# A change to a kernel

A Trainium2 kernel in raw Bass. Each change is traced through the code before it is run; then its result is given, and at the end why.

## The inputs

From the reference program:

~~~python
kernel_name = 'mk_pixart_seq_d4_seqx_r8_2be6e0'
~~~

The reference program's inputs, by name, type and shape:

~~~text
x: float32 [8, 56, 128]
ctx_1024: float32 [8, 1500, 128]
cond_1024: float32 [8, 128]
L0_xcond_Wq: float32 [128, 128]
L0_xcond_bq: float32 [128]
L0_xcond_Wkv: float32 [128, 256]
L0_xcond_bkv: float32 [256]
L0_xcond_Wp: float32 [128, 128]
L0_xcond_bp: float32 [128]
L0_xcond_Wss_q: float32 [128, 256]
L0_xcond_bss_q: float32 [256]
L0_xcond_Wss_kv: float32 [128, 256]
L0_xcond_bss_kv: float32 [256]
L1_xcond_ln_gamma: float32 [128]
L1_xcond_ln_beta: float32 [128]
L1_xcond_Wq: float32 [128, 128]
L1_xcond_Wk: float32 [128, 128]
L1_xcond_Wv: float32 [128, 128]
L1_xcond_router_W: float32 [384, 3]
L1_xcond_router_b: float32 [3]
L1_xcond_e_w1: float32 [3, 384, 256]
L1_xcond_e_b1: float32 [3, 256]
L1_xcond_e_w2: float32 [3, 256, 128]
L1_xcond_e_b2: float32 [3, 128]
L1_xcond_gate_w1: float32 [384, 128]
L1_xcond_gate_b1: float32 [128]
L1_xcond_gate_w2: float32 [128, 128]
L1_xcond_gate_b2: float32 [128]
L1_xcond_out_w: float32 [128, 128]
L1_xcond_out_b: float32 [128]
L2_xcond_W_mod: float32 [128, 768]
L2_xcond_b_mod: float32 [768]
L2_xcond_W_qkv: float32 [128, 384]
L2_xcond_b_qkv: float32 [384]
L2_xcond_W_proj: float32 [128, 128]
L2_xcond_b_proj: float32 [128]
L2_xcond_W_qc: float32 [128, 128]
L2_xcond_b_qc: float32 [128]
L2_xcond_W_kvc: float32 [128, 256]
L2_xcond_b_kvc: float32 [256]
L2_xcond_W_cproj: float32 [128, 128]
L2_xcond_b_cproj: float32 [128]
L2_xcond_W_mlp1: float32 [128, 512]
L2_xcond_b_mlp1: float32 [512]
L2_xcond_W_mlp2: float32 [512, 128]
L2_xcond_b_mlp2: float32 [128]
L3_xcond_adaln_w: float32 [128, 768]
L3_xcond_adaln_b: float32 [768]
L3_xcond_qkv_w: float32 [128, 384]
L3_xcond_qkv_b: float32 [384]
L3_xcond_sa_proj_w: float32 [128, 128]
L3_xcond_sa_proj_b: float32 [128]
L3_xcond_q_w: float32 [128, 128]
L3_xcond_q_b: float32 [128]
L3_xcond_kv_w: float32 [128, 256]
L3_xcond_kv_b: float32 [256]
L3_xcond_ca_proj_w: float32 [128, 128]
L3_xcond_ca_proj_b: float32 [128]
L3_xcond_fc1_w: float32 [128, 512]
L3_xcond_fc1_b: float32 [512]
L3_xcond_fc2_w: float32 [512, 128]
L3_xcond_fc2_b: float32 [128]
~~~

## The kernel

This version passes the check below. Parts that the changes do not touch are left out, as marked.

~~~python
from contextlib import ExitStack
import concourse.bass as bass
import numpy as np
from concourse import mybir
F32 = mybir.dt.float32
BF16 = mybir.dt.bfloat16
ALU = mybir.AluOpType
ACT = mybir.ActivationFunctionType
AX = mybir.AxisListType
B, LQ, D = 8, 56, 128
S = 1500
NH, HD = 16, 8
NT = B * LQ
NC = 12
CK = S // NC
KB = 500
NJ = S // KB
CJ = KB // CK
HQ = NH * LQ
HALF = HQ // 2
GROUPS = [(3 * g, 3) for g in range(4)] + [(12, 2), (14, 2)]
# ... lines 22 to 28 stand in the diff
FIRST_ROW = 2
OW = HD + 1
GW = 32
ONE = 24
MLP = 4 * D
TWO_ONES = float(np.array([0x3F803F80], np.uint32).view(np.float32)[0])
# ... lines 35 to 62 left out
MODS_L0 = slice(0, 4)
MODS_LATER = slice(4, 16)
SCALES_L0 = slice(0, 2)
SCALES_LATER = slice(4, 8)
MOD = {m[0]: n for n, m in enumerate(MODS)}
# ... lines 68 to 84 left out
HEAD_OF = [2 * (p % PAIRS) + p // 64 for p in range(D)]
FEATURE_AT = [HD * HEAD_OF[p] + (p // PAIRS) % HD for p in range(D)]
# ... lines 87 to 89 left out
GELU_IN = 0.7978845608028654
GELU_CUBE = 0.044715
REPLICA = 16 * len(SLOTS)
# ... lines 93 to 100 stand in the diff
class Ticks:
    def __init__(self, sem, names):
        assert len(set(names)) == len(names), [n for n in names if names.count(n) > 1]
        self.sem, self.names, self.at = sem, names, 0
    def done(self, ins, name):
        assert self.names[self.at] == name, (self.names[self.at], name)
        self.at += 1
        return ins.then_inc(self.sem, 1)
    def after(self, name):
        return self.names.index(name) + 1
class Periods:
    def __init__(self, sem, steps):
        self.sem, self.names, self.leads = sem, [n for n, _ in steps], [d for _, d in steps]
        assert len(set(self.names)) == len(self.names)
        self.at = 0
    def start(self, eng, batches):
        self.has = {d: batches.get(d) is not None for d in (-1, 0, 1, 2)}
        self.at = 0
        if not any(self.has[d] for d in self.leads):
            self.at = len(self.names)
    def done(self, ins, name):
# ... lines 122 to 125 left out
        self.at = i + 1
# ... lines 127 to 129 left out
        return ins.then_inc(self.sem, step)
    def end(self):
        assert self.at in (0, len(self.names)), (self.at, self.names)
# ... lines 133 to 135 left out
    def after(self, name, n):
        return n * len(self.names) + self.place(name, 0)
def wait_steps(eng, n, *steps):
    last = {}
    for plan, name, d in steps:
        last[plan] = max(last.get(plan, -9999), plan.place(name, d))
    for plan, at in last.items():
        eng.wait_ge(plan.sem, n * len(plan.names) + at)
# ... lines 144 to 150 left out
def later_periods(body, eng, after_first=None):
# ... lines 152 to 163 left out
def pixart_program(nc, ctx_nat, ctx_T, x_T, cond_T, weights, vectors, identity, out):
    ctx = ExitStack()
    with ctx:
        def sb(name, shape, dt=F32):
            return ctx.enter_context(nc.sbuf_tensor(name, shape, dt))
        def pb(name, shape):
            return ctx.enter_context(nc.psum_tensor(name, shape, F32))
        def sem(name):
            return ctx.enter_context(nc.semaphore(name))
# ... lines 173 to 180 left out
        mean_mat = sb("mean_mat", [D, D])
        nat_sb = sb("nat_sb", [D, 2, NC, D])
        ctx_mv = sb("ctx_mv", [CK, B, NC, 2])
        bn_tmp = sb("bn_tmp", [CK, NC, 6])
        norm_now = sb("norm_now", [CK, 3, NC])
        bf16_ones = sb("bf16_ones", [2, 1])
        hat_sb = sb("hat_sb", [CK, NC, D])
        ctxT_sb = sb("ctxT_sb", [D, S])
# ... lines 189 to 195 stand in the diff
        own_maxb = sb("own_maxb", [D, PAIRS, B], BF16)
        own_maxparts = sb("own_maxparts", [D, 2, PAIRS, B])
# ... lines 198 to 200 left out
        val_sb = sb("val_sb", [CK, 2, NC, len(GROUPS) * GW])
        prob_sb = sb("prob_sb", [D, PROBS, HQ])
        fold_sb = sb("fold_sb", [D, 64])
        max_sb = sb("max_sb", [D, PAIRS, NJ])
        max1 = sb("max1", [D, PAIRS])
        maxb = sb("maxb", [D, PAIRS], BF16)
        maxparts = sb("maxparts", [D, PAIRS, 2])
# ... lines 208 to 217 left out
        score_ps = pb("score_ps", [D, 2, 2, 512])
# ... lines 219 to 224 left out
        def vec(name, j=0, half=False):
            at = V_AT[name] + j
            return (vec_half if half else vec_sb)[:, at:at + 1]
        part_flat = part_sb[:, :, :].rearrange("p a k -> p (a k)").bitcast(F32)
# ... lines 229 to 232 left out
        def scratch(i):
            return (key_sb[:, :] if i < 3 else prob_flat)[:, (i % 3) * NT:(i % 3 + 1) * NT]
# ... lines 235 to 243 stand in the diff
            return ap.rearrange("p (b q) -> p b q", q=LQ)
        def mod(name):
            return mod_sb[:, MOD[name], :].unsqueeze(2).broadcast_to([D, B, LQ])
        x_t, xc_t, xh_t, q_t, k_t, o_t = (T(i) for i in range(6))
        tok_var = sb("tok_var", [TOK, 4])
        tok_rstd = sb("tok_rstd", [TOK, 4])
# ... lines 250 to 255 stand in the diff
        logit = (q_t, k_t, o_t)
        hidden = [T(9), T(10), T(11), T(13), scratch(0), scratch(1)]
        curve = [T(8), T(14), scratch(2), scratch(3), scratch(4), scratch(5)]
        def settle(eng):
            eng.sem_inc(settled, 1)
        def slot_rows(slot):
            return slice(FIRST_ROW + slot, FIRST_ROW + slot + 15 * ROW_STEP + 1, ROW_STEP)
        def load_context(sp, to, n, loaded):
            sp.dma_start(to[0:NAT_SPLIT, :, :], ctx_nat[n, 0:NAT_SPLIT]).then_inc(loaded, 16)
            sp.dma_start(to[NAT_SPLIT:CK, :, :], ctx_nat[n, NAT_SPLIT:CK]).then_inc(loaded, 16)
        def stack_queries(sp, ready, stacked):
            for part in range(3):
                ready(sp, part)
                for slot, (_, qpart) in enumerate(SLOTS):
                    if qpart == part:
                        sp.dma_start(qstack[slot_rows(slot), 0:PAIRS * B * QB]
                                     .rearrange("r (p k) -> r p k", p=PAIRS),
                                     qpart_sb[:, part, :, :, :].rearrange("r b e q -> r (b e q)"))\
                            .then_inc(stacked, 16)
        def stack_keys(sp, src, part, u, cols, stacked):
            for slot, (kpart, _) in enumerate(SLOTS):
                if kpart == part:
                    sp.dma_start(kstack[slot_rows(slot), u, :, cols], src[:, part, cols])\
                        .then_inc(stacked, 16)
        class Heads:
            def __init__(self, tag, wkey, wval, bkey, bval, hat, modulated=False):
# ... lines 282 to 288 stand in the diff
                    beside = {1: ["OT", *T3], 2: ["OTT", "K0"], 3: mm[0:3], 4: ["K1", *mm[3:5]], 5: mm[5:8],
                              6: mm[8:11], 7: ["K2", *mm[11:13]], 8: mm[13:16], 9: mm[16:19], 10: mm[19:22],
                              11: mm[22:24]}
                else:
                    beside = {1: ["K0", "OT"], 2: ["OTT"], 3: ["K1", *mm[0:2]], 4: mm[2:5], 5: ["K2", *mm[5:8]],
                              6: mm[8:11], 7: mm[11:14], 8: mm[14:16], 9: mm[16:19], 10: mm[19:21], 11: mm[21:24]}
                pe = []
                for c in range(NC):
                    more = beside.get(c, [])
                    pe += [f"S{c}", *more[:-1]] + ([f"PV{c // 2 - 1}"] if c and c % 2 == 0 else []) + more[-1:]
                pe += [f"PV{NPV - 1}", "V0", "V1", "MTa", "MTb", "V2"]
                act = []
                for c in range(NC):
                    act += [f"E{c}", *(T3 if c == 1 else [])]
                    for j in J:
                        if f"K{j}" in beside.get(c, []):
                            act += [f"k0.{j}", f"K{j}"]
                act += ["V0", "V1", "shift1", "V2"]
                dve = ["O", "sum0", "sum1", "norm0", "norm1", "OTT", *mm, "maxall", "maxb", "part0", "part1", "shift0"]
                pool = (["deps", "dpow", "norm", "hat0", "hat1", "hat2"] if hat else []) + [f"{s}{j}" for j in J for s in ("rest", "k1.", "k2.")]
                LEAD = {"S": 0, "P": 0, "E": 0, "O": -1, "s": -1, "n": -1, "T": 2, "K": 2, "V": 2, "k": 2, "h": 2, "r": 2, "d": 2}
# ... lines 310 to 314 left out
                def context(eng, n):
                    mine = of_context[eng]
                    return n in mine if isinstance(mine, tuple) else n[0] in mine
                self.context = context
                self.plans = {}
                for eng, order in self.orders.items():
                    for which in (False, True):
                        steps = [(n, lead(n)) for n in order if context(eng, n) == which]
                        kind = "context" if which else "attention"
# ... lines 324 to 330 stand in the diff
                for j in J:
                    self.reader |= {f"T{j}": ("act", f"T{j}"), f"K{j}": ("act", f"K{j}"), f"V{j}": ("act", f"V{j}")}
                for m in mm:
# ... lines 334 to 344 left out
            def context_T(self, u):
                return ctxT_sb[:, :] if self.hat else nat_sb[:, u, :, :].rearrange("p c k -> p (c k)")[:, 0:S]
            def at(self, eng, name, d=0):
                return self.plans[eng, self.context(eng, name)], name, d
            def after(self, eng, name, n):
                plan = self.at(eng, name)[0]
                return plan.sem, plan.after(name, n)
            def done(self, eng, ins, name):
                self.at(eng, name)[0].done(ins, name)
# ... lines 354 to 360 left out
            def run(self, eng, engine, emit, prev, cur, nxt, far, third=None):
                batches = {-1: prev, 0: cur, 1: nxt, 2: far}
                first = not nxt and far
# ... lines 364 to 373 left out
                for name in self.orders[eng]:
                    if self.at(eng, name)[0] in plans and batches[self.lead(name)] and \
                            (third is None or name[0] in ("T", "kK", "V")[third]):
                        emit(name, batches[self.lead(name)], prev, cur, nxt)
# ... lines 378 to 380 left out
            def pe_step(self, pe):
                def emit(name, batch, prev, cur, nxt):
                    n, u, half = batch
                    free = self.ring_read(name) if name in self.bank else []
                    ps = ring_ps[:, self.bank[name], :] if name in self.bank else None
                    if name[0] == "T":
                        wait_steps(pe, n, self.at("pool", f"hat{name[1:]}"), *free)
                        j = int(name[1:])
                        for c in range(CJ):
                            last = pe.transpose(ps[:, c * CK:(c + 1) * CK], hat_sb[:, j * CJ + c, :],
                                                ident[0:CK, 0:CK])
                    elif name[0] == "K":
                        j = int(name[1:])
                        if self.loaded and j == 0:
                            pe.wait_ge(self.loaded[u], 16 * (half + 1))
                        wait_steps(pe, n, *([self.at("act", f"T{j}")] if self.hat else []), *free)
                        last = pe.matmul(ps[:, 0:KB], self.wkey, self.context_T(u)[:, j * KB:(j + 1) * KB],
                                         start=True, stop=True)
                    elif name[0] == "V":
                        j = int(name[1:])
                        wait_steps(pe, n, *free)
                        for c in range(CJ):
                            k0 = (j * CJ + c) * CK
                            last = pe.matmul(ps[0:CK, c * D:(c + 1) * D], self.context_T(u)[:, k0:k0 + CK], self.wval,
                                             start=True, stop=True)
                    elif name[0:2] == "MT":
                        wait_steps(pe, n, self.at("dve", "part1"), *free)
                        for i in range(4):
                            last = pe.transpose(ps[0:2, i * D:(i + 1) * D],
# ... lines 410 to 417 stand in the diff
                        last = pe.matmul(ps[:, 0:KB], queries(p, n, D), kstack[:, u, p, j * KB:(j + 1) * KB],
                                         start=True, stop=True)
                    elif name[0] == "S":
# ... lines 421 to 424 left out
                        elif prev:
                            need.append(self.at("act", f"E{NC - 2 + c}", -1))
# ... lines 427 to 433 stand in the diff
                        wait_steps(pe, n, self.at("act", f"E{2 * k + 1}"),
                                   *([self.at("act", "V2")] if k == 0 else []),
                                   *([self.at("dve", "O", -1)] if k == 0 and prev else []))
                        def attend(c, g, tile, at):
                            h0, nh = GROUPS[g]
                            return pe.matmul(oacc_ps[tile * GW:(tile + 1) * GW, at:at + nh * LQ],
                                             val_sb[0:CK, u, c, g * GW:(g + 1) * GW],
                                             prob_sb[0:CK, c % PROBS, h0 * LQ:(h0 + nh) * LQ],
                                             start=(c == 0 and g < 4), stop=(c >= NC - 2), skip_group_check=True)
# ... lines 443 to 448 left out
                    elif name == "OT":
                        wait_steps(pe, n, self.at("dve", "O"), *free)
                        settle(pe)
# ... lines 452 to 457 left out
                    elif name == "OTT":
                        wait_steps(pe, n, self.at("dve", "norm1"), *free)
                        settle(pe)
# ... lines 461 to 463 left out
            def act_step(self, act):
                def emit(name, batch, prev, cur, nxt):
                    n, u, half = batch
                    ps = ring_ps[:, self.bank[name], :] if name in self.bank else None
                    if name[0] == "T":
                        j = int(name[1:])
                        act.wait_ge(*self.after("pe", name, n))
                        settle(act)
                        src, dst = ps[:, 0:KB], ctxT_sb[:, j * KB:(j + 1) * KB]
                        if self.modulated:
                            ins = act.activation(dst, src, ACT.Identity,
                                                 bias=mod_sb[:, MOD["L0.shift_kv"], bass.ds(n, 1)],
                                                 scale=mod_sb[:, MOD["L0.scale_kv"], bass.ds(n, 1)])
                        else:
                            ins = act.copy(dst, src)
                    elif name[0] in "kK":
                        j = int(name[-1])
# ... lines 481 to 489 stand in the diff
                        ins = act.activation(dst, src, ACT.Identity, bias=self.bkey)
                    elif name[0] == "V":
                        j = int(name[1:])
                        act.wait_ge(*self.after("pe", name, n))
                        src = ps[0:CK, :].rearrange("p (c k) -> p c k", c=CJ)
                        dst = val_sb[0:CK, u, j * CJ:(j + 1) * CJ, :].rearrange("p c (g k) -> p c g k", k=GW)
                        act.copy(dst[:, :, 0:4, 0:24], src[:, :, 0:96].rearrange("p c (g k) -> p c g k", k=24))
                        ins = act.copy(dst[:, :, 4:6, 0:16], src[:, :, 96:128].rearrange("p c (g k) -> p c g k", k=16))
                    elif name[0] == "E":
                        c = int(name[1:])
                        need = [self.at("pe", f"S{c}")]
                        if c < PROBS and prev:
                            need.append(self.at("pe", f"PV{(NC - PROBS + c) // 2}", -1))
# ... lines 503 to 505 left out
                        dst = prob_sb[0:CK, c % PROBS, :].rearrange("p (h q) -> p h q", h=2)
                        ins = act.activation(dst, score_ps[0:CK, c % 2, :, 0:HALF], ACT.Exp)
                    else:
                        act.wait_ge(*self.after("pe", "MTb", n))
                        settle(act)
                        ins = act.copy(*self.shift(1, n))
                    self.done("act", ins, name)
                return emit
            def shift(self, half, n):
                rows = ring_ps[0:2, self.bank[("MTa", "MTb")[half]], :].rearrange("r (p k) -> r p k", p=4)[:, :, 0:QB]
                dst = qstack[SHIFT_ROW:SHIFT_ROW + 2, 0:PAIRS * B * QB].rearrange("r (p k) -> r p k", p=PAIRS)
                return dst[:, 4 * half:4 * half + 4, bass.ds(n * QB, QB)], rows
            def dve_step(self, dve):
                def view(base, off, dims):
                    return bass.AP(tensor=base.tensor, offset=base.offset + off, ap=[list(base.ap[0])] + dims)
                def emit(name, batch, prev, cur, nxt):
                    n, u, half = batch
                    ps_ot = ring_ps[0:LQ, self.bank["OT"], :]
                    if name[0] == "M":
                        j, p = (int(t) for t in name[1:].split("."))
                        dve.wait_ge(*self.after("pe", name, n))
                        ins = dve.tensor_reduce(max_sb[:, p, j:j + 1], ring_ps[:, self.bank[name], 0:KB], AX.X, ALU.max)
                    elif name == "maxall":
                        dve.wait_ge(*self.after("dve", self.mm[-1], n))
                        ins = dve.tensor_reduce(max1[:, :], max_sb[:, :, :], AX.X, ALU.max)
                    elif name == "maxb":
                        dve.wait_ge(*self.after("dve", "maxall", n))
                        ins = dve.tensor_scalar(maxb[:, :], max1[:, :], -1.0, None, ALU.mult)
                    elif name == "part0":
                        dve.wait_ge(*self.after("dve", "maxb", n))
                        ins = dve.tensor_copy(maxparts[:, :, 0], maxb[:, :])
                    elif name == "part1":
                        ins = dve.scalar_tensor_tensor(maxparts[:, :, 1], max1[:, :], -1.0, maxb[:, :],
                                                       ALU.mult, ALU.subtract)
                    elif name == "shift0":
                        dve.wait_ge(*self.after("pe", "MTa", n))
                        ins = dve.tensor_copy(*self.shift(0, n))
                    elif name == "O":
                        dve.wait_ge(*self.after("pe", f"PV{NPV - 1}", n))
                        ins = dve.tensor_copy(o_sb[:, :], oacc_ps[:, 0:5 * LQ])
                    elif name == "sum0":
                        dve.wait_ge(*self.after("pe", "OT", n))
                        ins = dve.reciprocal(view(osum_r[:, :], 0, [[1, 3], [3, 4]]),
                                             view(ps_ot, ONE, [[128, 3], [GW, 4]]))
                    elif name == "sum1":
                        ins = dve.reciprocal(view(osum_r[:, :], 12, [[1, 2], [2, 2]]),
                                             view(ps_ot, 384 + ONE, [[64, 2], [GW, 2]]))
                    elif name == "norm0":
                        dve.wait_ge(*self.after("dve", "sum1", n))
                        ins = dve.tensor_tensor(view(on_sb[:, :], 0, [[8, 3], [24, 4], [1, 8]]),
                                                view(ps_ot, 0, [[136, 3], [GW, 4], [1, 8]]),
                                                view(osum_r[:, :], 0, [[1, 3], [3, 4], [0, 8]]), ALU.mult)
                    elif name == "norm1":
                        ins = dve.tensor_tensor(view(on_sb[:, :], 96, [[8, 2], [16, 2], [1, 8]]),
                                                view(ps_ot, 384, [[72, 2], [GW, 2], [1, 8]]),
                                                view(osum_r[:, :], 12, [[1, 2], [2, 2], [0, 8]]), ALU.mult)
                    elif name == "OTT":
                        dve.wait_ge(*self.after("pe", "OTT", n))
                        ins = dve.tensor_scalar(by_batch(o_t)[:, n, :], ring_ps[:, self.bank["OTT"], 0:LQ], self.bval,
                                                None, ALU.add)
                    self.done("dve", ins, name)
                return emit
            def pool_step(self, pool):
                def emit(name, batch, prev, cur, nxt):
                    n, u, half = batch
                    if name == "deps":
                        if nxt:
                            pool.wait_ge(*self.after("pool", f"hat{NJ - 1}", n - 1))
                        pool.wait_ge(stats_kept, STATS_AT[n] + 1 if self.modulated and isinstance(n, int) else B)
                        settle(pool)
                        ins = pool.tensor_tensor(norm_now[:, 2, :], ctx_mv[:, n, :, 1],
                                                 eps_keys[:, 0 if self.modulated else 1, :], ALU.add)
                    elif name == "dpow":
                        pool.wait_ge(*self.after("pool", "deps", n))
# ... lines 580 to 586 stand in the diff
                            pool.wait_ge(*self.after("pool", "norm", n))
                            pool.wait_ge(self.nat_loaded[u], NAT_DMAS * (half + 1))
                            if nxt:
                                pool.wait_ge(*self.after("pe", f"T{NJ - 1}", n - 1))
# ... lines 591 to 597 stand in the diff
                        rest = key_sb[:, cols]
                        if name[0] == "r":
                            pool.wait_ge(*self.after("act", f"K{j}", n))
                            ins = pool.tensor_tensor(rest, rest, part_sb[:, 0, cols], ALU.subtract)
                        elif name[1] == "1":
                            pool.wait_ge(*self.after("pool", f"rest{j}", n))
                            settle(pool)
                            ins = pool.tensor_copy(part_sb[:, 1, cols], rest)
                        else:
                            pool.wait_ge(*self.after("pool", f"k1.{j}", n))
                            ins = pool.tensor_tensor(part_sb[:, 2, cols], rest, part_sb[:, 1, cols], ALU.subtract)
                    self.done("pool", ins, name)
# ... lines 610 to 614 left out
            def clear_rows(self, pool, own_scores):
                pool.wait_ge(own_scores, B)
                pool.wait_ge(*self.after("pool", f"k2.{NJ - 1}", 0))
                pool.memset(qstack[SHIFT_ROW:SHIFT_ROW + 2, :].bitcast(F32), 0.0).then_inc(self.rows_clear, 1)
# ... lines 619 to 626 left out
            def sync_batch(self, sp, before, this):
                n, u, half = this
                last = isinstance(n, int) and n == B - 1
                if before and not last:
                    if self.hat:
                        sp.wait_ge(*self.after("pool", f"hat{NJ - 1}", before[0]))
                        self.load_nat(sp, n + 1, 1 - u)
# ... lines 634 to 644 stand in the diff
                    self.load_nat(sp, 1, 1)
                else:
                    self.load_T(sp, 0, 0)
# ... lines 648 to 655 left out
        class Own:
# ... lines 657 to 662 left out
            def tensor(self, pe, x_ready, meanwhile, meanwhile_read):
                s = self.s
                x_ready(pe)
                for b in range(B):
                    last = pe.matmul(score_ps[0:LQ, 0, b // 4, (b % 4) * D:(b % 4 + 1) * D], by_batch(xh_t)[:, b, :],
# ... lines 668 to 673 left out
                pe.wait_ge(s["queries_stacked"], REPLICA)
                pe.wait_ge(s["keys_stacked"], REPLICA)
                for k in range(B // 2):
                    pe.wait_ge(s["maxima"], k + 1)
                    for i in range(2):
                        n = 2 * k + i
                        for p in range(PAIRS):
                            last = pe.matmul(score_ps[:, k % 2, i, p * LQ:(p + 1) * LQ], queries(p, n, D),
                                             kstack[:, 1, p, n * LQ:(n + 1) * LQ], start=True, stop=True)
# ... lines 683 to 687 left out
                def scores(n, r):
                    for p in range(PAIRS):
                        at = (p % 4) * 2 * LQ
                        last = pe.matmul(score_ps[:, r, p // 4, at:at + 2 * LQ], kstack[:, 1, p, n * LQ:n * LQ + D],
# ... lines 692 to 717 left out
            def scalar(self, act, meanwhile):
# ... lines 719 to 730 left out
                with act.Fori(0, B // 2) as i:
                    for r in range(2):
                        act.wait_ge(s["scores"], 2 * i + r + 1)
                        act.wait_ge(s["attended"], 2 * i + r + 1)
                        act.activation(prob_sb[0:LQ, r, :].rearrange("p (h q) -> p h q", h=2),
                                       score_ps[0:LQ, r, :, 0:HALF], ACT.Exp).then_inc(s["probs"], 1)
            def vector(self, dve):
# ... lines 738 to 744 left out
                dve.tensor_scalar(own_maxb[:, :, :], own_max[:, :, :], -1.0, None, ALU.mult).then_inc(s["maxima"], 1)
                dve.wait_ge(s["maxima"], B // 2 + 3)
                dve.tensor_copy(own_maxparts[:, 0, :, :], own_maxb[:, :, :])
                dve.scalar_tensor_tensor(own_maxparts[:, 1, :, :], own_max[:, :, :], -1.0, own_maxb[:, :, :], ALU.mult,
                                         ALU.subtract).then_inc(s["max_parts"], 1)
                with dve.Fori(0, B // 2) as i:
# ... lines 751 to 754 left out
                    dve.tensor_tensor(own_out[:, :, :].rearrange("q r (h k) -> q r h k", k=HD), ps[:, :, :, 0:HD],
                                      own_rec[:, :, :].unsqueeze(3).broadcast_to([LQ, 2, NH, HD]),
                                      ALU.mult).then_inc(s["normed"], 1)
                    dve.wait_ge(s["turned"], i + 1)
                    dve.tensor_scalar(o_t[:, bass.ds(i * 2 * LQ, 2 * LQ)], ring_ps[:, 1, 0:2 * LQ], self.bval, None,
                                      ALU.add).then_inc(s["finished"], 1)
            def gpsimd(self, pool, rows_free, earlier):
# ... lines 762 to 766 left out
                pool.memset(qstack[SHIFT_ROW:SHIFT_ROW + 2, :].bitcast(F32), 0.0).then_inc(s["rows_clear"], 1)
# ... lines 768 to 780 left out
        class Evidence:
            def __init__(self):
                self.pe = Periods(sem("ev_pe_done"), [("PT0", 0), ("PT1", 0), ("S", 1), ("U", 0)])
# ... lines 784 to 795 left out
            def tensor(self, pe, before):
                P, A, V, G = self.pe, self.act, self.dve, self.pool
                before(pe)
                def body(cur, nxt):
                    P.start(pe, {0: cur, 1: nxt})
                    if cur:
                        n, u, half = cur
                        pe.wait_ge(V.sem, V.after("rec", n))
                        settle(pe)
                        for i in range(2):
                            for c in range(6):
                                k0 = (6 * i + c) * CK
# ... lines 808 to 810 left out
                    if nxt:
                        n, u, half = nxt
                        pe.wait_ge(self.loaded[u], 16 * (half + 1))
# ... lines 814 to 818 left out
                    if cur:
                        n, u, half = cur
                        pe.wait_ge(A.sem, A.after("PT1", n))
                        pe.wait_ge(self.nat_loaded[u], NAT_DMAS * (half + 1))
# ... lines 823 to 829 left out
            def scalar(self, act):
                P, A, V = self.pe, self.act, self.dve
                def body(cur, nxt):
                    A.start(act, {0: cur, 1: nxt})
                    if cur:
                        n, u, half = cur
# ... lines 836 to 839 left out
                    if nxt:
                        n, u, half = nxt
# ... lines 842 to 846 left out
            def vector(self, dve):
                P, A, V = self.pe, self.act, self.dve
                def body(cur, nxt):
                    V.start(dve, {0: cur, 1: nxt})
                    if cur:
                        n, u, half = cur
                        dve.wait_ge(A.sem, A.after("E", n))
                        V.done(dve.reciprocal(s_rec[:, :], s_sum[:, u, :]), "rec")
                    if nxt:
                        n, u, half = nxt
                        dve.wait_ge(P.sem, P.after("S", n))
                        V.done(dve.tensor_reduce(s_max[:, u, :], self.scores(), AX.XY, ALU.max, negate=True), "max")
                    if cur:
                        n, u, half = cur
# ... lines 861 to 867 left out
            def gpsimd(self, pool, before):
                P, G = self.pe, self.pool
                before(pool)
                def body(cur, nxt):
                    G.start(pool, {0: cur, 1: nxt})
                    if nxt:
                        n, u, half = nxt
                        if cur:
                            pool.wait_ge(P.sem, P.after("S", cur[0]))
# ... lines 877 to 880 left out
            def sync(self, sp):
# ... lines 882 to 885 left out
                def body(cur, nxt):
                    if not cur or isinstance(cur[0], int) and cur[0] >= B - 2:
                        return
                    n, u, half = cur
                    sp.wait_ge(P.sem, P.after("S", n))
# ... lines 891 to 894 left out
        class Dense:
# ... lines 896 to 965 left out
            def to_blocks(self, act):
                for part in range(3):
                    act.wait_ge(self.dve.sem, self.dve.after(f"q.{'012'[part]}"))
                    for e in range(2):
                        half = slice(64 * e, 64 * e + 64)
# ... lines 971 to 1035 left out
        def own_dve(d, dve, l):
# ... lines 1037 to 1039 left out
            d.step(dve, dve.tensor_scalar(q_t, d.ps("own.q"), vec(NAMES[l]["qkv_b"], 0), HD ** -0.5, ALU.add, ALU.mult),
# ... lines 1041 to 1043 left out
            d.step(dve, dve.tensor_scalar(k_t, d.ps("own.k"), vec(NAMES[l]["qkv_b"], 1), None, ALU.add), "own.k")
# ... lines 1045 to 1054 left out
        def last_output(att):
            if isinstance(att, Own):
                return att.s["finished"], B // 2 + 1
            if isinstance(att, Heads):
                return att.after("dve", "OTT", B - 1)
            return att.dve.sem, att.dve.after("U", B - 1)
        def ready(d, name):
            return lambda eng, part="": eng.wait_ge(d.dve.sem, d.dve.after(f"{name}{part}"))
        def queries_ready(d):
            return lambda eng, part: eng.wait_ge(d.act.sem, d.act.after(f"b{part}1"))
# ... lines 1065 to 1074 stand in the diff
        STATS_AT = {n: n for n in range(B)}
        def stats_buffer(n):
            at = W_AT["L1_Wq"][0] + (n - 2) % 5 * NC * D
            spare = tok[0:CK, 7:11, :].rearrange("p a k -> p (a k)")[:, 0:NC * D] if n == 6 else                 w_sb[0:CK, at:at + NC * D]
            return spare.rearrange("p (c k) -> p c k", k=D)
        loaded_cond = sem("condition_loaded")
        loaded_early = sem("constants_loaded")
# ... lines 1082 to 1089 left out
        def _(sp):
            sp.dma_start(x_t, x_T).then_inc(loaded_x, 16)
            a0.load_nat(sp, 0, 0)
            sp.wait_ge(loaded_early, 32)
            a0.load_nat(sp, 1, 1)
# ... lines 1095 to 1107 stand in the diff
            sp.dma_start(w_sb[:, w1:W_L3], weights[:, w1:W_L3]).then_inc(loaded_w1, 16)
            sp.wait_ge(*a0.after("pe", f"S{NC - 1}", B - 1))
            evi.sync(sp)
# ... lines 1111 to 1118 left out
            sp.wait_ge(*a2.after("pe", f"S{NC - 1}", B - 1))
# ... lines 1120 to 1128 left out
            sp.wait_ge(stored, 16)
        @block.gpsimd
        def _(pool):
# ... lines 1132 to 1149 stand in the diff
            d1.ln_pool(pool, "ln")
            evi.gpsimd(pool, ready(d1, "qk"))
            own2.gpsimd(pool, lambda eng: eng.wait_ge(*last_output(evi)),
# ... lines 1153 to 1158 left out
            own3.gpsimd(pool, lambda eng: eng.wait_ge(*a2.after("pe", f"S{NC - 1}", B - 1)),
                        lambda eng: eng.wait_ge(*a2.after("pool", f"k2.{NJ - 1}", B - 1)))
# ... lines 1161 to 1168 left out
        def _(pe):
            pe.wait_ge(consts_ready, CONSTS)
            d = d0
            def modulations(which, step):
                for i, (_, name, _, j) in enumerate(MODS[which]):
                    last = pe.matmul(d0.ps(step)[:, i * B:(i + 1) * B], w(name, 0, j * D, D), cond_silu[:, :],
                                     start=True, stop=True)
                d0.pe.done(last, step)
            def first_modulations():
# ... lines 1178 to 1185 stand in the diff
            d.product(pe, "q", [(w("L0_Wq"), xh_t)])
            a0.first_context("pe", pe, 1)
            a0.first_context("pe", pe, 2)
# ... lines 1189 to 1253 left out
        def _(act):
# ... lines 1255 to 1257 left out
            act.dma_start(vec_sb[:, :], vectors).then_inc(loaded_early, 16)
            act.dma_start(ident[:, :], identity).then_inc(loaded_early, 16)
# ... lines 1260 to 1263 left out
            act.wait_ge(consts_ready, CONSTS)
            def fill(to, source, scale):
                return act.activation(to, source.broadcast_to([to.shape[0], to.shape[1]]), ACT.Copy, scale=scale)
# ... lines 1267 to 1272 stand in the diff
            a0.first_context("act", act, 1)
# ... lines 1274 to 1282 stand in the diff
            act.wait_ge(d.dve.sem, d.dve.after("gu"))
            d.act.done(act.activation(T(12), T(8), ACT.Tanh, scale=0.5), "gt")
# ... lines 1285 to 1288 left out
            d.act.done(act.activation(T(12), d.ps("g2"), ACT.Tanh, scale=0.25, bias=vec("L1_gate_b2", 0, half=True)),
                       "gt2")
            for i, (e, r) in enumerate(H):
# ... lines 1292 to 1309 left out
        def _(dve):
# ... lines 1311 to 1316 left out
            def statistics(n):
# ... lines 1318 to 1322 left out
                buffer = stats_buffer(n) if n >= 2 else nat_sb[0:CK, n, :, :]
                if k:
                    dve.wait_ge(stats_kept, k)
                for c in range(NC):
# ... lines 1327 to 1329 left out
                for c in range(NC):
# ... lines 1331 to 1345 left out
            def after_variances():
                dve.wait_ge(loaded_early, 32)
                d.step(dve, dve.tensor_scalar(vec_half[:, :], vec_sb[:, :], 0.5, None, ALU.mult), "half")
# ... lines 1349 to 1480 left out
~~~

## The check

Each version is built for the chip and then run in the instruction-level simulator with its race detector on. The run must end, and the outputs must be finite and agree with the reference within bounds. A version can fail by a data race, a semaphore race, a deadlock, NaN or inf, wrong values, a read of memory that it has not written, or a refusal by the build. The simulator fills memory that was never written with NaN and refuses most reads of bytes that still belong to an earlier tile.

## Change 1, to the kernel above

~~~diff
--- before.py
+++ after.py
@@ -22,7 +22,6 @@
 PAIRS = NH // 2
 NPV = NC // 2
 PROBS = 4
-KPAD = 4
 SLOTS = [(0, 0), (0, 1), (0, 2), (1, 0), (1, 1), (2, 0)]
 ROW_STEP = len(SLOTS) + 1
 SHIFT_ROW = 0
@@ -93,8 +92,8 @@
 QB = 2 * LQ
 TOK = NT // 4
 KEPT = 4
-CONSTS = 6
-BUFFERS = 3
+CONSTS = 7
+BUFFERS = 2
 VALUES = 3
 NAT_DMAS = 32
 NAT_SPLIT = 112
@@ -189,7 +188,7 @@
         key_sb = sb("key_sb", [D, S])
         part_sb = sb("part_sb", [D, 3, S], BF16)
         qpart_sb = sb("qpart_sb", [D, 3, B, 2, LQ], BF16)
-        kstack_all = sb("kstack", [D, 2, PAIRS * S + KPAD], BF16)
+        kstack = sb("kstack", [D, 2, PAIRS, S], BF16)
         qstack = sb("qstack", [D, PAIRS * B * QB + 16], BF16)
         own_val = sb("own_val", [LQ, B, NH, OW])
         own_max = sb("own_max", [D, PAIRS, B])
@@ -235,9 +234,8 @@
         prob_flat = prob_sb[:, :, :].rearrange("p a k -> p (a k)")
         kpart_sb = prob_flat[:, 0:3 * NT // 2].bitcast(BF16).rearrange("p (a k) -> p a k", a=3)
         qsplit_sb = prob_flat[:, 3 * NT // 2:3 * NT].bitcast(BF16).rearrange("p (a k) -> p a k", a=3)
-        kstack = kstack_all[:, :, 0:PAIRS * S].rearrange("d u (p k) -> d u p k", p=PAIRS)
-        def key_window(u, p, c):
-            return kstack_all[:, u, p * S + c * CK:p * S + c * CK + D]
+        def window(c):
+            return D if c < NC - 1 else CK
         def queries(p, n, cols=QB):
             return qstack[:, bass.ds((p * B + n) * QB, cols)]
         def by_batch(ap):
@@ -250,6 +248,7 @@
         minus_half = sb("minus_half", [TOK, 4])
         minus_half_keys = sb("minus_half_keys", [CK, NC])
         eps_keys = sb("eps_keys", [CK, 2, NC])
+        minus_one_keys = sb("minus_one_keys", [CK, NC])
         consts_ready = sem("constants_ready")
         settled = sem("settled")
         ev_t = T(6)
@@ -282,7 +281,7 @@
                 self.tag, self.wkey, self.wval, self.bkey, self.bval = tag, wkey, wval, bkey, bval
                 self.hat, self.modulated = hat, modulated
                 J = range(NJ)
-                mm = [f"M{j}.{p}" for p in range(PAIRS) for j in J]
+                mm = [f"M{j}.{p}" for j in J for p in range(PAIRS)]
                 self.mm = mm
                 T3 = [f"T{j}" for j in J] if hat else []
                 if hat:
@@ -324,7 +323,7 @@
                         self.plans[eng, which] = Periods(sem(f"{tag}_{eng}_{kind}_done"), steps) if steps else None
                 self.loaded = [sem(f"{tag}_contextT_loaded{u}") for u in range(2)] if not hat else None
                 self.nat_loaded = [sem(f"{tag}_context_loaded{u}") for u in range(2)] if hat else None
-                self.stacked = [sem(f"{tag}_keys_stacked{u}") for u in range(2)]
+                self.stacked = [[sem(f"{tag}_keys_stacked{u}_columns{j}") for j in J] for u in range(2)]
                 self.qstacked = sem(f"{tag}_queries_stacked")
                 self.rows_clear = sem(f"{tag}_rows_clear")
                 self.reader = {}
@@ -410,8 +409,9 @@
                                                 maxparts[:, i + (4 if name == "MTb" else 0), :], ident[:, :])
                     elif name[0] == "M":
                         j, p = (int(t) for t in name[1:].split("."))
+                        if p == 0:
+                            pe.wait_ge(self.stacked[u][j], REPLICA * (half + 1))
                         if name == self.mm[0]:
-                            pe.wait_ge(self.stacked[u], REPLICA * (half + 1))
                             pe.wait_ge(self.qstacked, REPLICA)
                             pe.wait_ge(self.rows_clear, 1)
                         wait_steps(pe, n, *free)
@@ -427,7 +427,8 @@
                         wait_steps(pe, n, *need)
                         for p in range(PAIRS):
                             at = (p % 4) * 2 * LQ
-                            last = pe.matmul(score_ps[:, c % 2, p // 4, at:at + 2 * LQ], key_window(u, p, c),
+                            last = pe.matmul(score_ps[0:window(c), c % 2, p // 4, at:at + 2 * LQ],
+                                             kstack[:, u, p, c * CK:c * CK + window(c)],
                                              queries(p, n), start=True, stop=True)
                     elif name[0] == "P":
                         k = int(name[2:])
@@ -481,9 +482,9 @@
                         cols, src = slice(j * KB, (j + 1) * KB), ring_ps[:, self.bank[f"K{j}"], 0:KB]
                         if name[0] == "k":
                             act.wait_ge(*self.after("pe", f"K{j}", n))
-                            if j == 0 and nxt:
-                                act.wait_ge(self.stacked[1 - u], REPLICA * (half + 1 if u else half))
-                                wait_steps(act, n, self.at("pool", f"k2.{NJ - 1}", -1))
+                            if nxt:
+                                act.wait_ge(self.stacked[1 - u][j], REPLICA * (half + 1 if u else half))
+                                wait_steps(act, n, self.at("pool", f"k2.{j}", -1))
                             dst = part_sb[:, 0, cols]
                         else:
                             dst = key_sb[:, cols]
@@ -580,7 +581,7 @@
                         ins = pool.tensor_tensor(norm_now[:, 0, :], norm_now[:, 2, :], minus_half_keys[:, :], ALU.pow)
                     elif name == "norm":
                         settle(pool)
-                        ins = pool.tensor_copy(norm_now[:, 1, :], ctx_mv[:, n, :, 0])
+                        ins = pool.tensor_tensor(norm_now[:, 1, :], ctx_mv[:, n, :, 0], minus_one_keys[:, :], ALU.mult)
                     elif name[0:3] == "hat":
                         j = int(name[3:])
                         if j == 0:
@@ -591,7 +592,7 @@
                         settle(pool)
                         for c in range(j * CJ, (j + 1) * CJ):
                             ins = pool.tensor_scalar(hat_sb[:, c, :], nat_sb[0:CK, u, c, :], norm_now[:, 1, c:c + 1],
-                                                    norm_now[:, 0, c:c + 1], ALU.subtract, ALU.mult)
+                                                    norm_now[:, 0, c:c + 1], ALU.add, ALU.mult)
                     else:
                         j = int(name[-1])
                         cols = slice(j * KB, (j + 1) * KB)
@@ -634,11 +635,13 @@
                     else:
                         sp.wait_ge(*self.after("pe", f"V{NJ - 1}", before[0]))
                         self.load_T(sp, n + 1, 1 - u)
-                if not isinstance(n, int) or n >= 2:
-                    sp.wait_ge(*self.after("pe", f"S{NC - 1}", n - 2))
-                for part, (eng, name) in enumerate((("act", "k0"), ("pool", "k1"), ("pool", "k2"))):
-                    sp.wait_ge(*self.after(eng, f"{name}.{NJ - 1}", n))
-                    stack_keys(sp, part_sb, part, u, slice(0, S), self.stacked[u])
+                for j in range(NJ):
+                    if not isinstance(n, int) or n >= 2:
+                        sp.wait_ge(*self.after("pe", f"S{(j + 1) * CJ - 1}", n - 2))
+                        settle(sp)
+                    for part, (eng, name) in enumerate((("act", "k0"), ("pool", "k1"), ("pool", "k2"))):
+                        sp.wait_ge(*self.after(eng, f"{name}.{j}", n))
+                        stack_keys(sp, part_sb, part, u, slice(j * KB, (j + 1) * KB), self.stacked[u][j])
             def sync_load(self, sp):
                 if self.hat:
                     self.load_nat(sp, 0, 0)
@@ -1065,10 +1068,11 @@
         a0, a2, a3 = att0, att_ctx["L2"], att_ctx["L3"]
         own2, own3 = att_own["L2"], att_own["L3"]
         buffers_ready = sem("buffers_ready")
-        second_stack = kstack_all[:, 1, :].bitcast(F32)
+        def key_stack(u):
+            return kstack[:, u, :, :].rearrange("p a k -> p (a k)").bitcast(F32)
         queries_cleared = sem("query_buffers_cleared")
         values_cleared = sem("value_buffers_cleared")
-        keys_cleared = sem("second_key_stack_prepared")
+        keys_cleared = sem("key_stacks_prepared")
         stats_loaded = {n: sem(f"statistics_context_loaded{n}") for n in range(2, B)}
         stats_done = sem("statistics_done")
         stats_kept = sem("statistics_kept")
@@ -1095,13 +1099,13 @@
             sp.wait_ge(loaded_w0, 16)
             for n in range(2, 7):
                 load_context(sp, stats_buffer(n), n, stats_loaded[n])
-            sp.wait_ge(buffers_ready, 2)
+            sp.wait_ge(keys_cleared, 1)
             a0.sync_batch(sp, None, (0, 0, 0))
             sp.wait_ge(queries_cleared, 1)
             stack_queries(sp, queries_ready(d0), a0.qstacked)
             sp.wait_ge(stats_done, STATS_AT[2] + 1)
             load_context(sp, stats_buffer(7), 7, stats_loaded[7])
-            sp.wait_ge(keys_cleared, 2)
+            sp.wait_ge(keys_cleared, 3)
             a0.sync_later(sp)
             w1 = W_AT["L1_Wq"][0]
             sp.wait_ge(stats_kept, B)
@@ -1132,18 +1136,17 @@
             pool.memset(mean_mat[:, :], 1.0 / D).then_inc(consts_ready, 1)
             pool.memset(minus_half[:, :], -0.5).then_inc(consts_ready, 1)
             pool.memset(minus_half_keys[:, :], -0.5).then_inc(consts_ready, 1)
+            pool.memset(minus_one_keys[:, :], -1.0).then_inc(consts_ready, 1)
             pool.memset(bf16_ones[:, :], TWO_ONES).then_inc(consts_ready, 1)
             for i, eps in enumerate((1e-5, 1e-6)):
                 pool.memset(eps_keys[:, i, :], eps).then_inc(consts_ready, 1)
             pool.wait_ge(consts_ready, CONSTS)
-            pool.memset(kstack_all[:, 0, :].bitcast(F32), 0.0).then_inc(buffers_ready, 1)
+            pool.memset(kstack[:, 0, :, :].bitcast(F32), 0.0).then_inc(buffers_ready, 1)
             pool.wait_ge(buffers_ready, 1)
-            pool.memset(kstack_all[SHIFT_ROW:SHIFT_ROW + 2, 0, :].bitcast(F32), TWO_ONES).then_inc(buffers_ready, 1)
-            pool.wait_ge(buffers_ready, 2)
             d0.ln_pool(pool, "ln")
             a0.first_context("pool", pool)
             pool.memset(own_val[:, :, :, :], 1.0).then_inc(buffers_ready, 1)
-            pool.wait_ge(buffers_ready, 3)
+            pool.wait_ge(buffers_ready, 2)
             pool.wait_ge(queries_cleared, 1)
             pool.sem_inc(a0.rows_clear, 1)
             a0.later("pool", pool)
@@ -1178,8 +1181,8 @@
                 pe.wait_ge(loaded_w0, 16)
                 pe.wait_ge(d0.dve.sem, d0.dve.after("silu"))
                 modulations(MODS_L0, "mods0")
+                pe.wait_ge(loaded_early, 32)
             pe.wait_ge(loaded_x, 16)
-            pe.wait_ge(loaded_early, 32)
             d.ln_pe(pe, "ln", None, first_modulations)
             a0.first_context("pe", pe, 0)
             pe.wait_ge(d.dve.sem, d.dve.after("m.shifted"))
@@ -1267,6 +1270,8 @@
             fill(qstack[:, :].bitcast(F32), mean_mat[:, 0:1], 0.0).then_inc(queries_cleared, 1)
             fill(qpart_sb[:, :, :, :, :].rearrange("p a b e q -> p (a b e q)").bitcast(F32), mean_mat[:, 0:1], 0.0)\
                 .then_inc(queries_cleared, 1)
+            act.wait_ge(buffers_ready, 1)
+            fill(key_stack(0)[SHIFT_ROW:SHIFT_ROW + 2, :], bf16_ones[:, :], 1.0).then_inc(keys_cleared, 1)
             act.wait_ge(d.dve.sem, d.dve.after("scales0"))
             act.wait_ge(values_cleared, VALUES)
             a0.first_context("act", act, 0)
@@ -1274,9 +1279,9 @@
             act.wait_ge(queries_cleared, 2)
             d.to_blocks(act)
             a0.first_context("act", act, 2)
-            fill(second_stack, mean_mat[:, 0:1], 0.0).then_inc(keys_cleared, 1)
-            act.wait_ge(keys_cleared, 1)
-            fill(second_stack[SHIFT_ROW:SHIFT_ROW + 2, :], bf16_ones[:, :], 1.0).then_inc(keys_cleared, 1)
+            fill(key_stack(1), mean_mat[:, 0:1], 0.0).then_inc(keys_cleared, 1)
+            act.wait_ge(keys_cleared, 2)
+            fill(key_stack(1)[SHIFT_ROW:SHIFT_ROW + 2, :], bf16_ones[:, :], 1.0).then_inc(keys_cleared, 1)
             a0.later("act", act)
             evi.scalar(act)
             d = d2
~~~

### Trace

1. The hunks, in order.
   - Constants: `KPAD` goes; `CONSTS` 6→7; `BUFFERS` 3→2.
   - `kstack` becomes `[D, 2, PAIRS, S]` without the 4-element pad.
   - `key_window` is replaced by `window(c)`: 128 columns, or 125 for chunk 11.
   - `minus_one_keys` is a new [125, 12] SBUF tensor.
   - `mm` becomes j-major; `stacked` becomes a semaphore per buffer and column block.
   - PE M steps wait per block. PE S steps write `score_ps[0:window(c)]`.
   - ACT `k0.j` waits per block.
   - Pool `norm` stores minus the mean, and `hat` adds it.
   - `sync_batch` stacks per block, with `settle(sp)`.
   - `key_stack(u)` replaces `second_stack`; `keys_cleared` now counts to 3; the shift rows of stack 0 move from Pool to ACT.
   - The PE wait on `loaded_early` moves into `first_modulations`.

2. Constants. Increments of `consts_ready` on Pool: `mean_mat`, `minus_half`, `minus_half_keys`, `minus_one_keys`, `bf16_ones` and two `eps_keys`, making 7. `CONSTS = 7` agrees. `buffers_ready` receives one from the memset of stack 0 and one from `own_val`, making 2, equal to `BUFFERS`. Pool waits for 1 before it issues the second, so ACT's `act.wait_ge(buffers_ready, 1)` can only be met by the stack-0 memset.

3. Preparing stack 0. Could a DMA land before the memset or the ones?
   - Pool zeroes all of `kstack[:, 0, :, :]`.
   - ACT waits for that, then writes rows 0 and 1 from `bf16_ones`, whose memset is covered by `act.wait_ge(consts_ready, CONSTS)`.
   - The fill is an fp32 Copy at scale 1.0 of 0x3F803F80, so the two bf16 ones keep their bits. The shape is [2, 6000] from a [2, 1] broadcast, the form already used for stack 1.
   - SP waits `keys_cleared >= 1` before `a0.sync_batch(sp, None, (0, 0, 0))`. Slot rows begin at `FIRST_ROW` = 2 and end at 2+5+105 = 112, so they miss the ones.
   - PE reads all rows only after `stacked`, which follows SP's wait. The chain is closed.

4. `keys_cleared`. ACT increments it three times: stack 0 ones, stack 1 zeros, stack 1 ones. The Trainium skill's PSUM page states that the ScalarE queue is strict FIFO. ACT waits for 2 before the third. SP waits for 1 and later 3. Each value belongs to one increment. The wait for 2 orders the overlapping zeros and ones of stack 1.

5. Does the start-up cycle? ACT now blocks on Pool's first big memset. Before it, Pool waits only for its own constants. SP blocks on ACT's fill, which needs nothing from SP's stacking. No cycle appears. The 3-D `kstack[:, 0, :, :].bitcast(F32)` has even strides (1500 elements, 24000 per partition) and an even offset, so it reinterprets as 8×750 words.

6. `window(c)`. For c = 0 the keys are columns 0..127 of one pair; for c = 10, 1250..1377; for c = 11, 1375..1499, exactly to the end. The pad is no longer needed. The output for c = 11 has 125 partitions, starting at 0. The reader is `score_ps[0:CK, c % 2, :, 0:HALF]` with CK = 125, so the three unwritten rows are not read there. Own reads at most column 392+127 = 519, inside 1500.

7. M order and its waits. `M0.0` comes first, and `p == 0` happens at M0.0, M1.0 and M2.0, with each preceding its block's other matmuls. Each block receives six slot DMAs per context: 3+2+1 over parts 0, 1 and 2. That is 96 = `REPLICA`, and PE waits `REPLICA * (half + 1)`. For n = 0 this is 96, for n = 2 192, for n = 7 (u = 1, half = 3) 384. The queries and `rows_clear` waits stay at `self.mm[0]`. DVE lists the same `mm`, and `maxall` waits for `self.mm[-1]`, now M2.7, still the last reduce. `max_sb[:, p, j]` is indexed by name, so order does not alter it.

8. Can S read an unstacked block? S3 reads columns 375..502, so it reaches block 1. The M steps of the same context lead the S steps in the pipeline, and they waited for all three blocks on the same engine. This closes for S7 too, which reaches 1002.

9. Overwriting a key buffer. SP writes block j for n after S{4j+3} of n−2: S3, S7, S11. Readers of columns 0..499 are S0..S3; of 500..999, S3..S7; of 1000..1499, S7..S11. The three-column overreach goes to a later block, whose wait is later. The M reads of n−2 precede its S steps on PE, and the Trainium skill's tensor-engine page says matmuls start and end in program order. For n = 2, S3 of batch 0 frees block 0; for n = 7, S3 of batch 5. No read is exposed.

10. Reusing `part_sb`. ACT's `k0.j` of n writes block j of part 0 after `stacked[1 - u][j]`. For n = 1 (u = 1, half = 0) the value is 96, batch 0's; for n = 2 (u = 0, half = 1) it is 96, batch 1's; for n = 7 it is 384, batch 6's. Since 96 covers all three parts, Pool's `k1.j` and `k2.j` are safe as well: they follow `rest.j`, which waits for ACT's `K{j}`, behind `k0.j`. The wait for `k2.{j}` at −1 keeps `key_sb` and part 0 from being changed under Pool. DMAs of other blocks use disjoint columns.

11. Could a later increment meet an earlier wait on a block semaphore? Block j of context n+2 is issued only after S of n, hence after PE's M wait for n, and only after ACT's `k0.j` of n+2, hence after ACT's wait at n+1. Neither wait can be met by a mix of two contexts.

12. Per-block SP order. SP waits k0.0, k1.0, k2.0, then block 1, then block 2. ACT's `k0.1` depends on the previous context's block 1, which SP has already issued before coming to this context. S of n−2 does not need keys of n. No cycle closes. `settle(sp)` increments a semaphore that no printed line waits on.

13. Minus mean. `norm` computes mean × (−1) over [125, 12], and `hat` computes (x + (−mean)) × rstd: the same value. Both operands are in SBUF, legal for Pool. `minus_one_keys` is written before Pool's wait for CONSTS. Rewriting `norm_now[:, 1]` is held by `deps`, which waits for the prior `hat2`.

14. `loaded_early` on PE. The identity arrives by that semaphore. `first_context("pe", pe, 0)` transposes with `ident` after `ln_pe` has been given the callback. Whether `ln_pe` touches `ident` before it calls `first_modulations` is in lines left out. The printed lines show the callback waiting for `loaded_early` and only `a0` transposes afterwards.

15. Resources. SBUF changes by 16 bytes less per partition in `kstack` and 48 more in `minus_one_keys`, before rounding. Semaphores grow by 4 for each Heads object, 12 over three, against the Trainium skill's 256. Neither total can be formed from the printed lines.

16. Weighing. No fault was reached. The riskiest new access is the per-block key DMA into a buffer that attention still reads, and `sp.wait_ge(*self.after("pe", f"S{(j + 1) * CJ - 1}", n - 2))` closes it, the three-column overreach included. What stays open is the hidden order within `ln_pe`. The forecast is a pass.

Verdict before the run: it passes the check (chance of passing: 77 in 100).

### Result

The version passed the check. It also gave the right result on a Trainium2 chip.

## Why change 1 passed

A near version failed with a data race:

~~~text
RaceCondition: Single-core race (core 0)
READ(kstack) without proper synchronization with prior op WRITE(kstack) that updates att0_keys_stacked0_columns0 to 112, but this READ only waited on att0_keys_stacked0_columns0 >= 96. The prior op is SDMA packets on HWDGE queue of SP (qSPDynamicHW) engines 0,1,2,3,4,5,6,7,8,9,10,11,12,13,14,15 (#63 on engine 0).
[cut]
~~~

From that version to this one:

~~~diff
--- before.py
+++ after.py
@@ -23,5 +23,4 @@
 NPV = NC // 2
 PROBS = 4
-KPAD = 4
 SLOTS = [(0, 0), (0, 1), (0, 2), (1, 0), (1, 1), (2, 0)]
 ROW_STEP = len(SLOTS) + 1
@@ -190,5 +189,5 @@
         part_sb = sb("part_sb", [D, 3, S], BF16)
         qpart_sb = sb("qpart_sb", [D, 3, B, 2, LQ], BF16)
-        kstack_all = sb("kstack", [D, 2, PAIRS * S + KPAD], BF16)
+        kstack = sb("kstack", [D, 2, PAIRS, S], BF16)
         qstack = sb("qstack", [D, PAIRS * B * QB + 16], BF16)
         own_val = sb("own_val", [LQ, B, NH, OW])
@@ -236,7 +235,6 @@
         kpart_sb = prob_flat[:, 0:3 * NT // 2].bitcast(BF16).rearrange("p (a k) -> p a k", a=3)
         qsplit_sb = prob_flat[:, 3 * NT // 2:3 * NT].bitcast(BF16).rearrange("p (a k) -> p a k", a=3)
-        kstack = kstack_all[:, :, 0:PAIRS * S].rearrange("d u (p k) -> d u p k", p=PAIRS)
-        def key_window(u, p, c):
-            return kstack_all[:, u, p * S + c * CK:p * S + c * CK + D]
+        def window(c):
+            return D if c < NC - 1 else CK
         def queries(p, n, cols=QB):
             return qstack[:, bass.ds((p * B + n) * QB, cols)]
@@ -430,5 +428,6 @@
                         for p in range(PAIRS):
                             at = (p % 4) * 2 * LQ
-                            last = pe.matmul(score_ps[:, c % 2, p // 4, at:at + 2 * LQ], key_window(u, p, c),
+                            last = pe.matmul(score_ps[0:window(c), c % 2, p // 4, at:at + 2 * LQ],
+                                             kstack[:, u, p, c * CK:c * CK + window(c)],
                                              queries(p, n), start=True, stop=True)
                     elif name[0] == "P":
@@ -1071,5 +1070,5 @@
         buffers_ready = sem("buffers_ready")
         def key_stack(u):
-            return kstack_all[:, u, :].bitcast(F32)
+            return kstack[:, u, :, :].rearrange("p a k -> p (a k)").bitcast(F32)
         queries_cleared = sem("query_buffers_cleared")
         values_cleared = sem("value_buffers_cleared")
@@ -1143,5 +1142,5 @@
                 pool.memset(eps_keys[:, i, :], eps).then_inc(consts_ready, 1)
             pool.wait_ge(consts_ready, CONSTS)
-            pool.memset(kstack_all[:, 0, :].bitcast(F32), 0.0).then_inc(buffers_ready, 1)
+            pool.memset(kstack[:, 0, :, :].bitcast(F32), 0.0).then_inc(buffers_ready, 1)
             pool.wait_ge(buffers_ready, 1)
             d0.ln_pool(pool, "ln")
~~~

The riskiest place is freeing a key buffer block by block. SP rewrites block 0 (columns 0..499 of every pair) once `S3` of context n-2 is done, while `S4` to `S11` of that context still read.

In the near version `key_window` reads `p * S + c * CK` plus 128 flat columns. At c = 11 that is columns 1375..1502 of a 1500-column pair: the last three are columns 0..2 of pair p+1, in block 0 (for the last pair, the pad). `S3` does not cover that read. The message fits: `updates att0_keys_stacked0_columns0 to 112` is 96 + 16, the first slot DMA of the next context in buffer 0, against a reader that waited only for 96. The message does not name the instruction; it is likely `S11` of batch 0.

`window(c)` returns `CK` at c = 11, so `kstack[:, u, p, c * CK:c * CK + window(c)]` ends at column 1499. The remaining overreach, `S3` to 502 and `S7` to 1002, goes into a later block, freed by a later S step. The kernel before the change had the wide window too; there SP waited for `S{NC - 1}` before stacking anything.

The rule, from the code and the message: a block's freeing wait must follow its last reader. The extra columns feed only rows 125..127, which `score_ps[0:CK, ...]` never reads; the near version on a chip: not run.

The trace in hindsight. The forecast was right. Steps 6 and 9 decided it: chunk 11 ends at 1499, and each block's readers end at `S3`, `S7` and `S11`.

The gap is in step 6: it treats the shorter window only as making the pad unnecessary, and does not see that 128 columns at c = 11 would enter the next pair's block 0. The last step therefore credits the S wait alone, which was in the near version too; `window(c)` is what makes that wait sufficient.

Steps 8 and 9 assume M precedes S for a context, though the lead of M is in left-out lines. Step 14 rests on the hidden `ln_pe`; step 15 formed no total. The pass settles these three for the simulator, and the correct chip run shows that the version builds and gives the right result there.

To carry over. When one whole-buffer wait is split into waits per column block, list every reader of each block by flat address, including fixed-width windows that run past a row's end into the next row's first block.
